# A change to a kernel

A Trainium2 kernel in Tile. Each change is traced through the code before it is run; then its result is given, and at the end why.

## The kernel

This version passes the check below. Parts that the changes do not touch are left out, as marked.

~~~python
import itertools
from contextlib import ExitStack
import concourse.bass as bass
import concourse.tile as tile
from concourse import mybir
from concourse.masks import make_identity
from concourse._compat import with_exitstack
F32 = mybir.dt.float32
I32 = mybir.dt.int32
BF16 = mybir.dt.bfloat16
U8 = mybir.dt.uint8
AF = mybir.ActivationFunctionType
ALU = mybir.AluOpType
AX = mybir.AxisListType
PSUM = bass.MemoryType.PSUM
DRAM = bass.MemoryType.DRAM
P = 128
N = 512
NT = N // P
D = 256
DK = D // P
H0, HO, T0 = 4, 64, 5
DI, DS, NH, HD = 512, 64, 8, 64
NC = DI // P
DIN = 2 * DI + 2 * DS + NH
# ... lines 26 to 31 stand in the diff
CH = 16
class Consts:
    pass
def setup_consts(nc, const):
    c = Consts()
    c.ident = const.tile([P, P], F32, name="ident")
    make_identity(nc, c.ident)
    c.mhalf = const.tile([P, 16], F32, name="mhalf")
    nc.gpsimd.memset(c.mhalf, -0.5)
    return c
def rstd_of(nc, small, c, var, n, eps, scale=1.0):
    ve = small.tile([P, n], F32, tag=f"ve{n}", name="ve")
    nc.gpsimd.tensor_scalar(ve, var, scale, eps, ALU.mult, ALU.add)
    rs = small.tile([P, n], F32, tag=f"rs{n}", name="rs")
    nc.gpsimd.tensor_tensor(rs, ve, c.mhalf[:, :n], ALU.pow)
    return rs
def layernorm(nc, small, c, dst, src, n):
    st = small.tile([P, n, 6], F32, tag=f"bnst{n}", name="bnst")
    mv = small.tile([P, n, 2], F32, tag=f"bnmv{n}", name="bnmv")
    for i in range(n):
        nc.vector.bn_stats(st[:, i, :], src[:, i, :])
        nc.vector.bn_aggr(mv[:, i, :], st[:, i, :])
    rs = rstd_of(nc, small, c, mv[:, :, 1], n, LN_EPS)
    for i in range(n):
        nc.vector.tensor_scalar(
            dst[:, i, :], src[:, i, :], mv[:, i, 0:1], rs[:, i : i + 1], ALU.subtract, ALU.mult
        )
def layers_per_batch(ctx, tc, c, a, X3, odd=None):
    nc = tc.nc
# ... lines 61 to 69 stand in the diff
        t = (pool or wp).tile([P, src.shape[0] // P, cols], F32, name=name)
        nc.sync.dma_start(out=t, in_=src.rearrange("(k p) c -> p k c", p=P))
        return t
    def load_row(src, name):
# ... lines 74 to 87 stand in the diff
    w0t = load_k(a.w0t, D, "w0t", wset)
    asrc = load_k(a.asrc, T0, "asrc", wset)
    adst = load_k(a.adst, T0, "adst", wset)
    bias0 = load_row(a.bias0, "bias0")
    gamma = load_row(a.gamma, "gamma")
    beta = load_row(a.beta, "beta")
    win = load_k(a.win, DIN, "win")
# ... lines 95 to 98 left out
    dcol = load_k(a.dcol, 1, "dcol")
    normw = load_k(a.normw, 1, "normw", wset)
    woutt = load_k(a.woutt, DI, "woutt", wset)
# ... lines 102 to 143 left out
    else:
# ... lines 145 to 151 left out
        ):
            for half in range(2):
                pw = score_weights0(vec, half, f"pwa{n}_{half}")
                for k in range(DK):
                    for to, f in places:
                        nc.vector.tensor_scalar(
                            sw0[:, k, to : to + H0].rearrange("p (j two) -> p j two", two=2)[:, :, half],
# ... lines 159 to 164 left out
        sgn0 = wp.tile([3 * H0, 1], F32, name="sgn0")
        nc.vector.memset(sgn0, 1.0)
        nc.vector.memset(sgn0[: 2 * H0], -1.0)
        sgn1 = wp.tile([3, 1], F32, name="sgn1")
        nc.vector.memset(sgn1, 1.0)
        nc.vector.memset(sgn1[:2], -1.0)
        neg1 = wp.tile([P, 1], F32, name="neg1")
# ... lines 172 to 184 stand in the diff
    nc.vector.tensor_scalar(convw, convw, 0.5, None, ALU.mult)
    nc.vector.tensor_scalar(convb, convb, 0.5, None, ALU.mult)
    aneg = wp.tile([P, NH], F32, name="aneg")
    nc.scalar.activation(aneg, alog, AF.Exp)
    nc.vector.tensor_scalar(aneg, aneg, -1.0, None, ALU.mult)
    wc = wp.tile([P, NC, D], F32, name="wc")
    for cc in range(NC):
        pw = bank(f"pwc{cc}")
        for k in range(DK):
            nc.tensor.matmul(
                pw[:, :D], woutt[:, k, cc * P : (cc + 1) * P], wlin[:, k, :],
                start=(k == 0), stop=(k == DK - 1),
            )
        nc.vector.tensor_scalar(wc[:, cc, :], pw[:, :D], normw[:, cc, :], None, ALU.mult)
    setup.close()
    io = ctx.enter_context(tc.tile_pool(name="io", bufs=2))
    one = ctx.enter_context(tc.tile_pool(name="one", bufs=1))
    two = ctx.enter_context(tc.tile_pool(name="two", bufs=2))
    def transposed(src, tag, name, pool):
        dst = one.tile([P, DK, N], F32, tag=tag, name=name)
        for k in range(DK):
            pt = bank(f"p{name}_{k}", pool)
# ... lines 207 to 223 left out
    def scores(w, msk, pbc, bias, pool, name):
        for it in range(NT):
            pw = bank(f"pw{name}_{it}", pool)
            nc.scalar.activation(pw, pbc, AF.Identity, bias=bias(it))
            nc.vector.copy_predicated(w[:, it, :], msk[:, it, :], pw)
    def softmax_T(w, wT, slope, sums, pool, name):
        mx = small.tile([P, NT], F32, tag=f"mx{slope}", name=f"mx{name}")
        for it in range(NT):
# ... lines 232 to 239 left out
        for it in range(NT):
# ... lines 241 to 244 left out
            pt = bank(f"pT{name}_{it}", pool)
# ... lines 246 to 252 left out
    def after0(b, state, x, o, hn):
        of = o.rearrange("p i d -> p (i d)")
# ... lines 255 to 259 left out
        mean = small.tile([P, G], F32, tag="mean", name=f"mean{b}")
        nc.vector.tensor_reduce(mean, og, AX.X, ALU.add)
        nc.vector.tensor_scalar(mean, mean, 1.0 / HO, None, ALU.mult)
        nc.vector.tensor_tensor(og, og, mean.unsqueeze(2).to_broadcast([P, G, HO]), ALU.subtract)
        yield
        sq = two.tile([P, NT, D], F32, tag="rowa", name=f"sq{b}")
        nc.scalar.activation(sq, o, AF.Square)
        vs = small.tile([P, G], F32, tag="vs", name=f"vs{b}")
        nc.vector.tensor_reduce(vs, sq.rearrange("p i (h e) -> p (i h) e", h=H0), AX.X, ALU.add)
        rs = rstd_of(nc, small, c, vs, G, 1e-6, scale=1.0 / HO)
        nc.vector.tensor_tensor(og, og, rs.unsqueeze(2).to_broadcast([P, G, HO]), ALU.mult)
        nc.gpsimd.tensor_tensor(o, o, gamma.unsqueeze(1).to_broadcast([P, NT, D]), ALU.mult)
        nc.gpsimd.tensor_tensor(x, x, o, ALU.add)
# ... lines 273 to 279 stand in the diff
        xn = two.tile([P, NT, D], F32, tag="rowa", name=f"xn{b}")
        layernorm(nc, small, c, xn, x, NT)
        nc.gpsimd.tensor_tensor(x, x, beta.unsqueeze(1).to_broadcast([P, NT, D]), ALU.add)
        msk = one.tile([P, T0 + 1, NT, N], U8, tag="msk", name=f"msk{b}")
        for t in range(T0 + 1):
            nc.vector.tensor_scalar(msk[:, t], adj, float(t), None, ALU.is_equal)
        msk1 = two.tile([P, NT, N], U8, tag="msk1", bufs=3, name=f"msk1_{b}")
        nc.vector.tensor_scalar(msk1, adj, 0.0, None, ALU.is_gt)
        yield
        xT = transposed(xn, "xT", f"xT{b}", psa)
        hn = one.tile([P, NT, D], F32, tag="hn", name=f"hn{b}")
        project(hn, xT, w0, f"hn{b}", psa)
        yield
        ed = one.tile([P, N], F32, tag="ed", name=f"ed{b}")
        esn = one.tile([P, NT, H0 * T0], F32, tag="esn", name=f"esn{b}")
# ... lines 295 to 299 left out
        for it in range(NT):
            for k in range(DK):
                nc.tensor.matmul(
                    pes[:, it * P : (it + 1) * P], xT[:, k, it * P : (it + 1) * P], was[:, k, :],
                    start=(k == 0), stop=(k == DK - 1),
                )
        nc.scalar.copy(esn, pes.rearrange("p (i r) -> p i r", i=NT)[:, :, : H0 * T0])
        yield
        sums = small.tile([P, H0, NT], F32, tag="sums", name=f"sums{b}")
        avT = two.tile([P, 2, N], F32, tag="rowa", name=f"avT{b}")
        for h in range(H0):
            w = two.tile([P, NT, N], F32, tag="w", name=f"w{b}_{h}")
            nc.vector.tensor_scalar(w, msk[:, 0], NEG, None, ALU.mult)
            for t in range(T0):
                r = T0 * h + t
                pbc = bank(f"pbe{b}_{r}", psa)
# ... lines 316 to 322 stand in the diff
            r0 = (h % 2) * HO
            pa = bank(f"pav{b}_{h}", psa)
            for j in range(NT):
                nc.tensor.matmul(
                    pa[r0 : r0 + HO, :], hn[:, j, h * HO : (h + 1) * HO], wT[:, j, :],
                    start=(j == 0), stop=(j == NT - 1),
                )
            nc.scalar.copy(avT[r0 : r0 + HO, h // 2, :], pa[r0 : r0 + HO, :])
            yield
        rinv = small.tile([P, NT, H0], F32, tag="rinv", name=f"rinv{b}")
        nc.vector.reciprocal(rinv, sums.rearrange("p h i -> p i h"))
        o = two.tile([P, NT, D], F32, tag="rowa", name=f"o{b}")
        for j in range(NT // 2):
            pt = bank(f"pavT{b}_{j}", psa)
# ... lines 337 to 353 left out
    def exponents(gT, sw, sgn, most, n, tag, name):
        pr = bank(f"pr{name}", psa)
        for k in range(DK):
            nc.tensor.matmul(pr[: 32 + 4 * n], sw[:, k, :], gT[:, k, :], start=(k == 0), stop=(k == DK - 1))
        nc.vector.tensor_reduce(most, pr[32 : 32 + 4 * n], AX.X, ALU.max)
        mx = small.tile([3 * n, 1], F32, tag=f"mx{tag}", name=f"mx{name}")
        nc.vector.tensor_tensor(mx, most[: 3 * n], sgn, ALU.mult)
        rows = one.tile([3 * n, N], F32, tag=f"rows{tag}", name=f"rows{name}")
        nc.scalar.activation(rows, pr[: 3 * n], AF.Exp, bias=mx)
        pc = bank(f"pc{name}", psa)
        for j in range(NT):
            nc.tensor.transpose(
                pc[:, j * 2 * n : (j + 1) * 2 * n], rows[: 2 * n, j * P : (j + 1) * P], c.ident[: 2 * n, : 2 * n]
            )
        cols = small.tile([P, NT, 2 * n], F32, tag=f"cols{tag}", name=f"cols{name}")
# ... lines 369 to 375 stand in the diff
        for j in range(NT):
            u = two.tile([P, N], F32, tag="u", name=f"u{name}_{j}")
            nc.scalar.activation(u, pb, AF.Relu, bias=neg1, scale=cols[:, j, h : h + 1])
# ... lines 379 to 385 stand in the diff
        xn = two.tile([P, NT, D], F32, tag="rowa", name=f"xn{b}")
        layernorm(nc, small, c, xn, x, NT)
        nc.gpsimd.tensor_tensor(x, x, beta.unsqueeze(1).to_broadcast([P, NT, D]), ALU.add)
        msk = one.tile([P, NT, N], BF16, tag="msk", name=f"msk{b}")
        nc.vector.tensor_scalar(msk, adj, 1.0, None, ALU.is_equal)
        sq = two.tile([P, NT, N], BF16, tag="w", name=f"sqa{b}")
        nc.scalar.activation(sq, adj, AF.Square, bias=neghalf, accum_out=chk[:, b : b + 1])
        yield
        xT = transposed(xn, "xT", f"xT{b}", psa)
# ... lines 395 to 401 stand in the diff
                nc.tensor.matmul(
                    pm[:, i * P : (i + 1) * P], msk[:, i, j * P : (j + 1) * P], identb, start=True, stop=True
                )
            nc.scalar.copy(adjT[:, j, :], pm)
            if j % 2:
                yield
        hn = one.tile([P, NT, D], F32, tag="hn", name=f"hn{b}")
        hb = one.tile([P, NT, H0, HO + 1], F32, tag="hb", name=f"hb{b}")
        for j in range(NT // 2):
            pp = bank(f"phn{b}_{j}", psa)
            for i in range(2):
                it = 2 * j + i
                for k in range(DK):
                    nc.tensor.matmul(
                        pp[:, i * D : (i + 1) * D], xT[:, k, it * P : (it + 1) * P], w0[:, k, :],
# ... lines 417 to 454 left out
    def mamba(b, state):
        x = state["x"]
        xm = two.tile([P, NT, D], F32, tag="row", bufs=1, name=f"xm{b}")
# ... lines 458 to 462 left out
        pd = bank(f"pdt{b}")
# ... lines 464 to 475 left out
        ee = small.tile([P, NT, NH], F32, tag="ee", name=f"ee{b}")
        nc.vector.scalar_tensor_tensor(ee, raw, -1.0, raw, ALU.mult, ALU.min)
        nc.scalar.activation(ee, ee, AF.Exp)
        u = small.tile([P, NT, NH], F32, tag="u", name=f"u{b}")
        nc.vector.tensor_scalar(u, ee, 2.0, None, ALU.add)
        nc.vector.reciprocal(u, u)
        nc.vector.tensor_tensor(u, u, ee, ALU.mult)
        u2 = small.tile([P, NT, NH], F32, tag="u2", name=f"u2{b}")
        nc.vector.tensor_tensor(u2, u, u, ALU.mult)
        q = small.tile([P, NT, NH], F32, tag="q", name=f"q{b}")
        nc.vector.tensor_scalar(q, u2, 2.0 / 17, None, ALU.mult)
        for m in (15, 13, 11, 9, 7, 5, 3):
            nc.vector.scalar_tensor_tensor(q, q, 2.0 / m, u2, ALU.add, ALU.mult)
# ... lines 489 to 511 stand in the diff
            for k in range(DK):
                nc.tensor.matmul(
# ... lines 514 to 529 stand in the diff
            nc.scalar.activation(
                acc, pz, AF.Identity, bias=convb[:, cc, :], scale=convw[:, cc, 3:4]
            )
            for k in range(2, -1, -1):
                s = 3 - k
                nc.vector.scalar_tensor_tensor(
                    acc[:, s:], pz[:, : N - s], convw[:, cc, k : k + 1], acc[:, s:], ALU.mult, ALU.add
                )
            nc.scalar.activation(pz, acc, AF.Tanh)
            if cc < NC:
# ... lines 540 to 558 stand in the diff
                nc.tensor.transpose(
                    px[:, cc * P : (cc + 1) * P], xh[:, cc, s * P : (s + 1) * P], c.ident
                )
            nc.vector.tensor_tensor(
                xdt[:, s, :].rearrange("p (h e) -> p h e", h=NH),
                px.rearrange("p (h e) -> p h e", h=NH),
                dt[:, s, :].unsqueeze(2).to_broadcast([P, NH, HD]),
# ... lines 566 to 613 stand in the diff
        yield
        for i in range(NT):
# ... lines 616 to 622 stand in the diff
                x[:, i, :], po[:, :D], rr[:, i : i + 1], x[:, i, :], ALU.mult, ALU.add
            )
        yield
    def after1(b, x, v):
        em = two.tile([P, NT, D], F32, tag="rowa", name=f"em{b}")
        nc.vector.tensor_scalar(em, v, 0.0, None, ALU.min)
        nc.scalar.activation(em, em, AF.Exp)
        vf, ef, xf = (t.rearrange("p i d -> p (i d)") for t in (v, em, x))
        nc.vector.scalar_tensor_tensor(vf, vf, 0.0, ef, ALU.max, ALU.add)
        nc.vector.scalar_tensor_tensor(xf, vf, -1.0, xf, ALU.add, ALU.add)
        nc.sync.dma_start(out=X3[:, b, :].rearrange("(i p) d -> p i d", p=P), in_=x)
        yield
    def attention1(b, state):
        x, msk1 = state["x"], state["msk1"]
        xg = two.tile([P, NT, D], F32, tag="rowa", name=f"xg{b}")
# ... lines 638 to 641 left out
        project(wh, gT, w1, f"wh{b}", psa)
        yield
        pfi = bank(f"pfi{b}")
        for it in range(NT):
# ... lines 646 to 649 left out
                )
        fi = small.tile([P, 2 * NT], F32, tag="fi", name=f"fi{b}")
        nc.vector.tensor_copy(fi, pfi[:, : 2 * NT])
        pfj = bank(f"pfj{b}")
        for k in range(DK):
            nc.tensor.matmul(
                pfj, wa[:, k, 1:2].to_broadcast([P, P]), gT[:, k, :], start=(k == 0), stop=(k == DK - 1)
# ... lines 657 to 663 stand in the diff
        yield from softmax_T(w, qT, 0.2, sum1, psa, f"v{b}")
        rinv1 = small.tile([P, NT], F32, tag="rinv1", name=f"rinv1_{b}")
        nc.vector.reciprocal(rinv1, sum1)
        v = two.tile([P, NT, D], F32, tag="rowa", name=f"ov{b}")
        for it in range(NT):
            po = bank(f"pov{b}_{it}")
            for j in range(NT):
                nc.tensor.matmul(
                    po[:, :D], qT[:, j, it * P : (it + 1) * P], wh[:, j, :],
                    start=(j == 0), stop=(j == NT - 1),
                )
            nc.vector.tensor_scalar(v[:, it, :], po[:, :D], rinv1[:, it : it + 1], None, ALU.mult)
        yield
        yield from after1(b, x, v)
    def plain1(b, state):
        x, adjT = state["x"], state["adjT"]
# ... lines 680 to 705 left out
        for it in range(NT):
            po = bank(f"pov{b}_{it}", psa)
# ... lines 708 to 737 left out
    if odd is not None:
# ... lines 739 to 746 left out
        nc.vector.tensor_reduce(fine[:, 1:2], chk, AX.X, ALU.min)
        nc.vector.tensor_tensor(fine[:, 0:1], fine[:, 0:1], fine[:, 1:2], ALU.mult)
        for most, n in ((mall0, H0), (mall1, 1)):
            pair = wp.tile([4 * n, n], F32, name=f"pair{n}")
            nc.vector.tensor_tensor(pair, c.ident[: 4 * n, 2 * n : 3 * n], c.ident[: 4 * n, 3 * n : 4 * n], ALU.add)
            pf = bank(f"pmost{n}")
            nc.tensor.matmul(pf[:nb, :n], most, pair, start=True, stop=True)
            low = wp.tile([nb, n], F32, name=f"low{n}")
            nc.vector.tensor_scalar(low, pf[:nb, :n], EXP_MAX, None, ALU.is_le)
            nc.vector.tensor_reduce(fine[:nb, 1:2], low, AX.X, ALU.min)
            nc.vector.tensor_tensor(fine[:, 0:1], fine[:, 0:1], fine[:, 1:2], ALU.mult)
        pf = bank("pfine")
        nc.tensor.matmul(pf[:1, :1], fine[:, 0:1], ones[:, 0:1], start=True, stop=True)
        nc.vector.tensor_scalar(odd, pf[:1, :1], P - 0.5, None, ALU.is_lt)
def recurrence(ctx, tc, c, a, X3, out):
# ... lines 762 to 768 stand in the diff
    ch = ctx.enter_context(tc.tile_pool(name="rc", bufs=2))
    small = ctx.enter_context(tc.tile_pool(name="rsm", bufs=2))
    psg = ctx.enter_context(tc.tile_pool(name="psg", bufs=3, space=PSUM))
    psx = ctx.enter_context(tc.tile_pool(name="psx", bufs=2, space=PSUM))
    wih = wp.tile([P, DK, Q, W], F32, name="wih")
    whh = wp.tile([P, DK, Q, W], F32, name="whh")
    bg = wp.tile([P, Q, W], F32, name="bg")
    bg2 = ch.tile([P, Q, W], F32, tag="x3", name="bg2")
    nc.vector.memset(wih[:, :, :, 4 * J :], 0.0)
    nc.vector.memset(whh[:, :, :, 4 * J :], 0.0)
    nc.vector.memset(bg, 0.0)
    nc.vector.memset(bg2, 0.0)
    order = (1, 0, 3, 2)
    for n, g in enumerate(order):
# ... lines 783 to 818 left out
    one = wp.tile([P, GB], F32, name="one")
# ... lines 820 to 833 left out
    NX = CH // 4
    def normalised(t0, out_):
        mv = small.tile([P, NX, 2], F32, tag="mv", name=f"mv{t0}")
        rs = [None]
        xs = []
        for n in range(NX):
            xt = xp_.tile([P, D], F32, tag=f"xt{n}", name=f"xt{t0}_{n}")
            nc.sync.dma_start(out=xt, in_=X3[t0 + 4 * n : t0 + 4 * n + 4].rearrange("t b d -> (t b) d"))
            xs.append(xt)
        def stats(n):
            bs = small.tile([P, 6], F32, tag="bs", name=f"bs{t0}_{n}")
            nc.vector.bn_stats(bs, xs[n])
            nc.vector.bn_aggr(mv[:, n, :], bs)
            if n == NX - 1:
                rs[0] = rstd_of(nc, small, c, mv[:, :, 1], NX, LN_EPS)
        def norm(n):
            nc.vector.tensor_scalar(
                xs[n], xs[n], mv[:, n, 0:1], rs[0][:, n : n + 1], ALU.subtract, ALU.mult
            )
        def turn(n):
            pt = psx.tile([P, DK, P], F32, tag="px", name=f"pxt{t0}_{n}")
# ... lines 855 to 866 stand in the diff
            nc.sync.dma_start(
                out=x3[q * GB : (q + 1) * GB],
                in_=X3[t0 : t0 + CH, :, q * J : (q + 1) * J].rearrange("t b j -> b t j"),
            )
        todo = []
        n = CH // 2
        for s in (slice(0, n), slice(n, CH)):
            r = R[:, t0 + s.start : t0 + s.stop, :]
            pf = pp[:, s.start : s.stop, :]
            pb = pp[:, s.start + 1 : s.stop + 1, :]
            m = gh[:, s, :]
            bc = [P, n, J]
            def one_(r=r, s=s):
                nc.vector.tensor_tensor(r, x3[:, s, :], hh[:, s, :], ALU.add)
            def two_(m=m, pf=pf):
                nc.vector.tensor_tensor(m, pf, fw.unsqueeze(1).to_broadcast(bc), ALU.mult)
            def three(r=r, m=m):
                nc.vector.tensor_tensor(r, r, m, ALU.add)
            def four(m=m, pb=pb):
                nc.vector.tensor_tensor(m, pb, bw.unsqueeze(1).to_broadcast(bc), ALU.mult)
            def five(r=r, m=m):
# ... lines 888 to 921 stand in the diff
        for t in range(T + 1):
            s = t % CH
            last = t == T
            if s == 0 and not last:
                t0 = t
                hh_was, gh_was, pp_was = hh, gh, pp
                hh = ch.tile([P, CH, J], F32, tag="hh", name=f"hh{t0}")
                gh = ch.tile([P, CH, J], F32, tag="gh", name=f"gh{t0}")
# ... lines 930 to 965 stand in the diff
                z = z2
            if t:
# ... lines 968 to 982 stand in the diff
        nc.vector.tensor_tensor(tot, pp[:, CH, :], bw, ALU.mult)
        step = min(32, T)
        for i, t0 in enumerate(range(0, T, step)):
            r = R[:, t0 : t0 + step, :]
            nc.vector.tensor_tensor(r, r, tot.unsqueeze(1).to_broadcast([P, step, J]), ALU.add)
            for q in range(Q):
                nc.sync.dma_start(
                    out=out[:, t0 : t0 + step, q * J : (q + 1) * J], in_=r[q * GB : (q + 1) * GB]
# ... lines 991 to 994 left out
def kernel_body(ctx: ExitStack, tc: tile.TileContext, a, out):
    nc = tc.nc
    nb = a.x.shape[0]
    const = ctx.enter_context(tc.tile_pool(name="const", bufs=1))
# ... lines 999 to 1001 left out
    odd = const.tile([1, 1], I32, name="odd")
# ... lines 1003 to 1069 left out
~~~

## The check

Each version is built for the chip and then run in the instruction-level simulator with its race detector on. The run must end, and the outputs must be finite and agree with the reference within bounds. A version can fail by a data race, a semaphore race, a deadlock, NaN or inf, wrong values, a read of memory that it has not written, or a refusal by the build. The simulator fills memory that was never written with NaN and refuses most reads of bytes that still belong to an earlier tile. Tile gives a tile its slot at its first write; tiles of one tag take their slots in the order in which the code first writes them, while other ready work may be reordered; a deadlock over slots is found when the kernel is built. The race detector takes semaphore waits and drains, with what follows from them, as order. Queue order serves between TensorE's matmuls and transposes, except in the row-tile case below; on another engine it does not order a compute instruction's write after an earlier compute instruction's read, whatever the distance. It also counts as data races, when nothing orders them, two engines on one PSUM bank and 32-partition quadrant, reads included; two matmuls from different row tiles of one tiling mode into one bank and quadrant; and two Pool instructions in which different Q7 cores both read or both write the same 16 partitions, the cores being counted from each operand's start partition. A wait on an engine's compute instruction covers its earlier compute instructions. Most reads of SBUF or PSUM bytes last written under another tensor's name are refused, padding included.

## Change 1, to the kernel above

~~~diff
--- before.py
+++ after.py
@@ -26,6 +26,7 @@
 NEG = -1.0e9
 LN_EPS = 1e-5
 MIN_F32 = -3.0e38
+LOW = -1.0e30
 TINY, HUGE = 1.0e-25, 1.0e37
 EXP_MAX = 80.0
 GB = 32
@@ -61,9 +62,8 @@
     nb = a.x.shape[0]
     wp = ctx.enter_context(tc.tile_pool(name="wp", bufs=1))
     small = ctx.enter_context(tc.tile_pool(name="small", bufs=3))
-    psw = ctx.enter_context(tc.tile_pool(name="psw", bufs=2 if odd is not None else 3, space=PSUM))
-    psa = ctx.enter_context(tc.tile_pool(name="psa", bufs=3 if odd is not None else 2, space=PSUM))
-    psr = ctx.enter_context(tc.tile_pool(name="psr", bufs=3, space=PSUM))
+    psa = ctx.enter_context(tc.tile_pool(name="psa", bufs=3, space=PSUM))
+    psr = ctx.enter_context(tc.tile_pool(name="psr", bufs=5, space=PSUM))
     def bank(name, pool=psr):
         return pool.tile([P, 512], F32, tag="bank", name=name)
     def load_k(src, cols, name, pool=None):
@@ -74,14 +74,36 @@
         t = wp.tile([P, src.shape[1]], F32, name=name)
         nc.sync.dma_start(out=t, in_=src.to_broadcast([P, src.shape[1]]))
         return t
-    tri = wp.tile([P, 512], F32, name="tri")
-    nc.gpsimd.memset(tri, 1.0)
-    nc.gpsimd.affine_select(
-        tri, tri, pattern=[[1, 512]], base=0, channel_multiplier=-1,
-        compare_op=ALU.is_ge, fill=0.0,
-    )
+    tri = wp.tile([P, P], F32, name="tri")
+    late = wp.tile([P, P], F32, name="late")
     ones = wp.tile([P, P], F32, name="ones")
     nc.gpsimd.memset(ones, 1.0)
+    nc.gpsimd.affine_select(
+        tri, ones, pattern=[[1, P]], base=0, channel_multiplier=-1, compare_op=ALU.is_ge, fill=0.0,
+    )
+    nc.vector.tensor_tensor(late, ones, tri, ALU.subtract)
+    masked = wp.tile([P, P], BF16, name="masked")
+    nc.vector.tensor_scalar(masked, late, LOW, None, ALU.mult)
+    identb = wp.tile([P, P], BF16, name="identb")
+    nc.vector.tensor_copy(identb, c.ident)
+    lane = wp.tile([P, 32], F32, name="lane")
+    nc.vector.tensor_reduce(lane, c.ident.rearrange("p (i k) -> p k i", k=32), AX.X, ALU.add)
+    low = wp.tile([P, 1], F32, name="low")
+    high = wp.tile([P, 1], F32, name="high")
+    nhigh = wp.tile([P, 1], F32, name="nhigh")
+    nc.vector.tensor_reduce(low, lane[:, :NH], AX.X, ALU.add)
+    nc.vector.tensor_reduce(high, lane[:, NH : 2 * NH], AX.X, ALU.add)
+    nc.vector.tensor_scalar(nhigh, high, -1.0, None, ALU.mult)
+    ofhead = wp.tile([P, NH], F32, name="ofhead")
+    nc.vector.tensor_tensor(ofhead, lane[:, :NH], lane[:, NH : 2 * NH], ALU.add)
+    ofpair = wp.tile([P, NC], F32, name="ofpair")
+    nc.vector.tensor_reduce(ofpair, lane[:, :NH].rearrange("p (c two) -> p c two", two=2), AX.X, ALU.add)
+    odd_ = wp.tile([P, 2], F32, name="odd_")
+    nc.vector.tensor_reduce(odd_, lane[:, :NH].rearrange("p (c two) -> p two c", two=2), AX.X, ALU.add)
+    halves = wp.tile([P, 2, DS], F32, name="halves")
+    nc.vector.tensor_copy(halves, odd_.unsqueeze(2).to_broadcast([P, 2, DS]))
+    quart = wp.tile([P, 1], F32, name="quart")
+    nc.vector.tensor_copy(quart, lane[:, 0:1])
     setup = ExitStack()
     wset = setup.enter_context(tc.tile_pool(name="wset", bufs=1))
     w0 = load_k(a.w0, D, "w0")
@@ -172,13 +194,11 @@
         nc.vector.memset(neg1, -1.0)
         neghalf = wp.tile([P, 1], F32, name="neghalf")
         nc.vector.memset(neghalf, -0.5)
-        identb = wp.tile([P, P], BF16, name="identb")
-        nc.vector.tensor_copy(identb, c.ident)
         sall = wp.tile([P, nb, H0 + 1, NT], F32, name="sall")
         chk = wp.tile([P, nb], F32, name="chk")
         mall0 = wp.tile([4 * H0, nb], F32, name="mall0")
         mall1 = wp.tile([4, nb], F32, name="mall1")
-    da = wp.tile([P, NT, P], F32, name="da")
+    da = wp.tile([P, NT, 32], F32, name="da")
     nc.gpsimd.memset(da, 0.0)
     for k in range(DK):
         nc.vector.tensor_scalar(win[:, k, 0:DI], win[:, k, 0:DI], 0.5, None, ALU.mult)
@@ -273,7 +293,7 @@
         state["x"] = x
         yield
     def attention0(b, state):
-        adj = io.tile([P, NT, N], I32, tag="adj", name=f"adj{b}")
+        adj = io.tile([P, NT, N], I32, tag="adj", bufs=1, name=f"adj{b}")
         nc.sync.dma_start(out=adj, in_=a.adj[b].rearrange("(i p) j -> p i j", p=P))
         x = io.tile([P, NT, D], F32, tag="x", bufs=3, name=f"x{b}")
         nc.sync.dma_start(out=x, in_=a.x[b].rearrange("(i p) d -> p i d", p=P))
@@ -316,7 +336,7 @@
                 nc.tensor.matmul(
                     pbc, c.ident[:, r : r + 1].to_broadcast([P, P]), ed, start=True, stop=True
                 )
-                scores(w, msk[:, t + 1], pbc, lambda it: esn[:, it, r : r + 1], psw, f"{b}_{r}")
+                scores(w, msk[:, t + 1], pbc, lambda it: esn[:, it, r : r + 1], psa, f"{b}_{r}")
                 yield
             wT = two.tile([P, NT, N], F32, tag="wT", name=f"wT{b}_{h}")
             yield from softmax_T(w, wT, 0.01, sums[:, h, :], psa, f"{b}_{h}")
@@ -369,7 +389,7 @@
         nc.vector.tensor_copy(cols.rearrange("p j r -> p (j r)"), pc[:, : NT * 2 * n])
         return rows, cols
     def weighted(rows, cols, n, h, adjT, name):
-        pb = bank(f"pb{name}", psw)
+        pb = bank(f"pb{name}", psa)
         r = 2 * n + h
         nc.tensor.matmul(pb, c.ident[: 3 * n, r : r + 1].to_broadcast([3 * n, P]), rows, start=True, stop=True)
         w = two.tile([P, NT, N], F32, tag="w", name=f"w{name}")
@@ -379,7 +399,7 @@
             nc.vector.scalar_tensor_tensor(w[:, j, :], u, 1.0, adjT[:, j, :], ALU.add, ALU.mult)
         return w
     def plain0(b, state):
-        adj = io.tile([P, NT, N], I32, tag="adj", name=f"adj{b}")
+        adj = io.tile([P, NT, N], I32, tag="adj", bufs=1, name=f"adj{b}")
         nc.sync.dma_start(out=adj, in_=a.adj[b].rearrange("(i p) j -> p i j", p=P))
         x = io.tile([P, NT, D], F32, tag="x", bufs=3, name=f"x{b}")
         nc.sync.dma_start(out=x, in_=a.x[b].rearrange("(i p) d -> p i d", p=P))
@@ -395,7 +415,7 @@
         yield
         rows, cols = exponents(xT, sw0, sgn0, mall0[:, b : b + 1], H0, "0", f"a{b}")
         yield
-        adjT = two.tile([P, NT, N], BF16, tag="adjT", bufs=3, name=f"adjT{b}")
+        adjT = two.tile([P, NT, N], U8, tag="adjT", bufs=3, name=f"adjT{b}")
         for j in range(NT):
             pm = bank(f"pm{b}_{j}", psa)
             for i in range(NT):
@@ -489,23 +509,35 @@
         nc.vector.scalar_tensor_tensor(q, q, 2.0, u, ALU.add, ALU.mult)
         dt = small.tile([P, NT, NH], F32, tag="dt", name=f"dt{b}")
         nc.vector.scalar_tensor_tensor(dt, raw, 0.0, q, ALU.max, ALU.add)
-        nc.vector.tensor_tensor(da[:, :, :NH], dt, aneg.unsqueeze(1).to_broadcast([P, NT, NH]), ALU.mult)
+        nc.vector.tensor_tensor(
+            da[:, :, : 2 * NH].rearrange("p i (two h) -> p i two h", two=2),
+            dt.unsqueeze(2).to_broadcast([P, NT, 2, NH]),
+            aneg.unsqueeze(1).unsqueeze(1).to_broadcast([P, NT, 2, NH]), ALU.mult,
+        )
         yield
         pcs = bank(f"pcs{b}")
-        for s in range(NT):
-            nc.tensor.matmul(
-                pcs[:, s * P :], da[:, s, :], tri[:, : N - s * P],
-                start=(s == 0), stop=(s == NT - 1),
-            )
-        csT = one.tile([P, N], F32, tag="csT", name=f"csT{b}")
-        nc.scalar.copy(csT, pcs)
-        pcn = bank(f"pcn{b}")
-        for s in range(NT):
-            nc.tensor.transpose(
-                pcn[:, s * NH : (s + 1) * NH], csT[:NH, s * P : (s + 1) * P], c.ident[:NH, :NH]
-            )
-        cs = small.tile([P, NT, NH], F32, tag="cs", name=f"cs{b}")
-        nc.vector.tensor_copy(cs.rearrange("p i h -> p (i h)"), pcn[:, : NT * NH])
+        for i in range(NT):
+            nc.tensor.matmul(pcs[32 * i : 32 * (i + 1), :P], da[:, i, :], tri, start=True, stop=True)
+        lhs = one.tile([P, P], F32, tag="lhs", name=f"lhs{b}")
+        nc.vector.tensor_scalar(lhs, pcs[:, :P], nhigh, low, ALU.mult, ALU.add)
+        rl = one.tile([P, P], F32, tag="rl", name=f"rl{b}")
+        nc.vector.tensor_scalar(rl, pcs[:, :P], low, high, ALU.mult, ALU.add)
+        ec = one.tile([P, P], F32, tag="ec", name=f"ec{b}")
+        nc.scalar.activation(ec, pcs[:, :P], AF.Exp)
+        pdc = bank(f"pdc{b}")
+        nc.tensor.matmul(pdc[:, : NT * NH], late, da[:, :, :NH], start=True, stop=True)
+        nc.tensor.matmul(pdc[:, NT * NH : 2 * NT * NH], ones, da[:, :, :NH], start=True, stop=True)
+        dec = small.tile([P, 2, NT, NH], F32, tag="dec", name=f"dec{b}")
+        nc.scalar.activation(dec.rearrange("p a i h -> p (a i h)"), pdc[:, : 2 * NT * NH], AF.Exp)
+        yield
+        rhs = one.tile([P, NH, P], F32, tag="rhs", name=f"rhs{b}")
+        nc.vector.tensor_tensor(
+            rhs, rl.unsqueeze(1).to_broadcast([P, NH, P]), ofhead.unsqueeze(2).to_broadcast([P, NH, P]), ALU.mult
+        )
+        ecp = one.tile([P, NC, P], F32, tag="ecp", name=f"ecp{b}")
+        nc.gpsimd.tensor_tensor(
+            ecp, ec.unsqueeze(1).to_broadcast([P, NC, P]), ofpair.unsqueeze(2).to_broadcast([P, NC, P]), ALU.mult
+        )
         yield
         def channels(col, name):
             pz = bank(name)
@@ -514,16 +546,16 @@
                     pz, win[:, k, col : col + P], mT[:, k, :], start=(k == 0), stop=(k == DK - 1)
                 )
             return pz
-        zs = two.tile([P, NC, N], F32, tag="wide", bufs=4, name=f"zs{b}")
+        zs = two.tile([P, NC, N], F32, tag="wide", bufs=4 if odd is not None else 3, name=f"zs{b}")
         for cc in range(NC):
             pz = channels(cc * P, f"pz{b}_{cc}")
             th = two.tile([P, N], F32, tag="th", name=f"thz{b}_{cc}")
             nc.scalar.activation(th, pz, AF.Tanh)
             nc.vector.scalar_tensor_tensor(zs[:, cc, :], th, 1.0, pz, ALU.add, ALU.mult)
             yield
-        xh = two.tile([P, NC, N], F32, tag="wide", bufs=4, name=f"xh{b}")
+        xh = two.tile([P, NC, N], F32, tag="wide", bufs=4 if odd is not None else 3, name=f"xh{b}")
         bT = one.tile([DS, N], F32, tag="bT", name=f"bT{b}")
-        cT = one.tile([DS, N], F32, tag="cT", name=f"cT{b}")
+        cT = one.tile([P, N], F32, tag="cT", name=f"cT{b}")
         for cc in range(NC + 1):
             pz = channels(DI + cc * P, f"px{b}_{cc}")
             acc = two.tile([P, N], F32, tag="acc", name=f"acc{b}_{cc}")
@@ -540,19 +572,10 @@
                 nc.vector.scalar_tensor_tensor(xh[:, cc, :], pz, 1.0, acc, ALU.add, ALU.mult)
             else:
                 nc.vector.scalar_tensor_tensor(bT, pz[:DS], 1.0, acc[:DS], ALU.add, ALU.mult)
-                nc.vector.scalar_tensor_tensor(cT, pz[DS:], 1.0, acc[DS:], ALU.add, ALU.mult)
+                nc.vector.scalar_tensor_tensor(cT[:DS], pz[DS:], 1.0, acc[DS:], ALU.add, ALU.mult)
+                nc.vector.scalar_tensor_tensor(cT[DS:], pz[DS:], 1.0, acc[DS:], ALU.add, ALU.mult)
             yield
-        off = [sum(N - j * P for j in range(s)) for s in range(NT + 1)]
-        cb = one.tile([P, off[NT]], F32, tag="cb", name=f"cb{b}")
-        for s in range(NT):
-            pb = bank(f"pcb{b}_{s}")
-            n = N - s * P
-            nc.tensor.matmul(
-                pb[:, :n], bT[:, s * P : (s + 1) * P], cT[:, s * P :], start=True, stop=True
-            )
-            nc.vector.tensor_tensor(cb[:, off[s] : off[s + 1]], pb[:, :n], tri[:, :n], ALU.mult)
-        yield
-        xdt = two.tile([P, NT, DI], F32, tag="wide", bufs=4, name=f"xdt{b}")
+        xdt = two.tile([P, NT, DI], F32, tag="wide", bufs=4 if odd is not None else 3, name=f"xdt{b}")
         for s in range(NT):
             px = bank(f"pxd{b}_{s}")
             for cc in range(NC):
@@ -566,48 +589,117 @@
                 ALU.mult,
             )
         yield
-        def decayed(h):
-            pb = bank(f"pbc{b}_{h}")
-            nc.tensor.matmul(pb, c.ident[:, h : h + 1].to_broadcast([P, P]), csT, start=True, stop=True)
-            g = two.tile([P, off[NT]], F32, tag="g", bufs=3, name=f"g{b}_{h}")
-            for s in range(NT):
-                nc.vector.tensor_scalar(
-                    g[:, off[s] : off[s + 1]], pb[:, s * P :], cs[:, s, h : h + 1], 0.0,
-                    ALU.subtract, ALU.min,
-                )
-            nc.scalar.activation(g, g, AF.Exp)
-            nc.gpsimd.tensor_tensor(g, g, cb, ALU.mult)
+        pbn = bank(f"pbn{b}")
+        for i in range(NT - 1):
+            nc.tensor.transpose(pbn[:, i * DS : (i + 1) * DS], bT[:, i * P : (i + 1) * P], c.ident[:DS, :DS])
+        bn = one.tile([P, NT - 1, 2, DS], F32, tag="bn", name=f"bn{b}")
+        nc.scalar.copy(
+            bn, pbn[:, : (NT - 1) * DS].rearrange("p (i n) -> p i n", n=DS).unsqueeze(2).to_broadcast([P, NT - 1, 2, DS])
+        )
+        xdd = one.tile([P, NT - 1, DI], F32, tag="xdd", name=f"xdd{b}")
+        for i in range(NT - 1):
+            nc.gpsimd.tensor_tensor(
+                xdd[:, i, :].rearrange("p (h e) -> p h e", h=NH), xdt[:, i, :].rearrange("p (h e) -> p h e", h=NH),
+                dec[:, 0, i, :].unsqueeze(2).to_broadcast([P, NH, HD]), ALU.mult,
+            )
+        yield
+        came = one.tile([P, NT - 1, DI], F32, tag="came", name=f"came{b}")
+        for i in range(NT - 1):
+            pst = bank(f"pst{b}_{i}")
+            nc.tensor.matmul(pst, bn[:, i].rearrange("p two n -> p (two n)"), xdd[:, i, :], start=True, stop=True)
+            if i == 0:
+                nc.scalar.copy(came[:, 0, :], pst)
+            else:
+                nc.vector.tensor_tensor(
+                    came[:, i, :].rearrange("p (h e) -> p h e", h=NH),
+                    came[:, i - 1, :].rearrange("p (h e) -> p h e", h=NH),
+                    dec[:, 1, i, :].unsqueeze(2).to_broadcast([P, NH, HD]), ALU.mult,
+                )
+                nc.vector.tensor_tensor(came[:, i, :], came[:, i, :], pst, ALU.add)
+            yield
+        ce = one.tile([P, NT - 1, NC, P], F32, tag="ce", name=f"ce{b}")
+        for i in range(1, NT):
+            pe = bank(f"pe{b}_{i}")
+            nc.tensor.matmul(
+                pe, halves[32 * i : 32 * (i + 1)].rearrange("p two n -> p (two n)"),
+                ecp[32 * i : 32 * (i + 1)].rearrange("p c l -> p (c l)"), start=True, stop=True,
+            )
+            nc.vector.tensor_tensor(
+                ce[:, i - 1], pe.rearrange("p (c l) -> p c l", c=NC),
+                cT[:, i * P : (i + 1) * P].unsqueeze(1).to_broadcast([P, NC, P]), ALU.mult,
+            )
+        yield
+        pcb = bank(f"pcb{b}")
+        for i in range(NT):
+            nc.tensor.matmul(
+                pcb[:, i * P : (i + 1) * P], bT[:, i * P : (i + 1) * P], cT[:DS, i * P : (i + 1) * P],
+                start=True, stop=True,
+            )
+        def decayed(q, j):
+            g = two.tile([P, 2, 4, P], F32, tag="g", name=f"g{b}_{q}_{j}")
+            pds = [bank(f"pd{b}_{q}_{i}") for i in (2 * j, 2 * j + 1)]
+            for pd in pds:
+                nc.tensor.matmul(pd, identb, masked.unsqueeze(1).to_broadcast([P, 4, P]), start=True, stop=False)
+            for i, pd in zip((2 * j, 2 * j + 1), pds):
+                nc.tensor.matmul(
+                    pd, lhs[32 * i : 32 * (i + 1)],
+                    rhs[32 * i : 32 * (i + 1), 4 * q : 4 * (q + 1), :].rearrange("p h l -> p (h l)"),
+                    start=False, stop=True,
+                )
+            for i, pd in enumerate(pds):
+                nc.scalar.activation(g[:, i].rearrange("p h l -> p (h l)"), pd, AF.Exp)
+            nc.vector.tensor_tensor(
+                g, g,
+                pcb[:, 2 * j * P : 2 * (j + 1) * P].rearrange("p (i l) -> p i l", i=2).unsqueeze(2).to_broadcast([P, 2, 4, P]),
+                ALU.mult,
+            )
             return g
-        yT = two.tile([P, NC, N], F32, tag="wide", bufs=4, name=f"yT{b}")
-        ahead = [decayed(h) for h in range(2)]
-        yield
-        for cc in range(NC):
-            py = bank(f"py{b}_{cc}")
-            for i in range(2):
-                h = 2 * cc + i
-                if h + 2 < NH:
-                    ahead.append(decayed(h + 2))
-                g = ahead.pop(0)
-                for s in range(NT):
-                    nc.tensor.matmul(
-                        py[i * HD : (i + 1) * HD, s * P :],
-                        xdt[:, s, h * HD : (h + 1) * HD], g[:, off[s] : off[s + 1]],
-                        start=(s == 0), stop=(s == NT - 1),
-                    )
-                yield
-            y = yT[:, cc, :]
-            nc.vector.scalar_tensor_tensor(y, xh[:, cc, :], dcol[:, cc, :], py, ALU.mult, ALU.add)
+        todo = [(q, j) for q in range(2) for j in range(NT // 2)]
+        def finish(cc, py):
+            y = xh[:, cc, :]
+            nc.vector.scalar_tensor_tensor(y, y, dcol[:, cc, :], py, ALU.mult, ALU.add)
             nc.gpsimd.tensor_tensor(y, y, zs[:, cc, :], ALU.mult)
             nc.scalar.activation(zs[:, cc, :], y, AF.Square)
-        yield
+        ahead = [decayed(*todo[0])]
+        yield
+        for n, (q, j) in enumerate(todo):
+            if n + 1 < len(todo):
+                ahead.append(decayed(*todo[n + 1]))
+                yield
+            g = ahead.pop(0)
+            if j == 0:
+                pys = [bank(f"py{b}_{2 * q + m}") for m in range(2)]
+            for i in range(2 * j, 2 * j + 2):
+                for k in range(4):
+                    h, r = 4 * q + k, k % 2
+                    nc.tensor.matmul(
+                        pys[k // 2][r * HD : (r + 1) * HD, i * P : (i + 1) * P],
+                        xdt[:, i, h * HD : (h + 1) * HD], g[:, i - 2 * j, k, :],
+                        start=(i == 0), stop=False,
+                    )
+            for i in range(max(1, 2 * j), 2 * j + 2):
+                for k in range(4):
+                    h, r = 4 * q + k, k % 2
+                    nc.tensor.matmul(
+                        pys[k // 2][r * HD : (r + 1) * HD, i * P : (i + 1) * P],
+                        came[r * DS : (r + 1) * DS, i - 1, h * HD : (h + 1) * HD],
+                        ce[r * DS : (r + 1) * DS, i - 1, h // 2, :],
+                        start=False, stop=(i == NT - 1),
+                    )
+            yield
+            if j == 0:
+                continue
+            for m, py in enumerate(pys):
+                finish(2 * q + m, py)
+            yield
         pss = bank(f"pss{b}")
         for cc in range(NC):
-            nc.tensor.matmul(pss, ones, zs[:, cc, :], start=(cc == 0), stop=(cc == NC - 1))
-        ssr = small.tile([1, N], F32, tag="ssr", name=f"ssr{b}", bufs=1)
-        nc.scalar.copy(ssr, pss[0:1, :])
-        pst = bank(f"pst{b}")
+            nc.tensor.matmul(pss[32 * cc : 32 * (cc + 1), :], ones[:, :32], zs[:, cc, :], start=True, stop=True)
+        ssr = one.tile([P, N], F32, tag="ssr", name=f"ssr{b}")
+        nc.scalar.copy(ssr, pss)
+        pst = bank(f"psc{b}")
         for i in range(NT):
-            nc.tensor.transpose(pst[:, i : i + 1], ssr[:, i * P : (i + 1) * P], c.ident[:1, :1])
+            nc.tensor.matmul(pst[:, i : i + 1], ssr[:, i * P : (i + 1) * P], quart, start=True, stop=True)
         ssc = small.tile([P, NT], F32, tag="ssc", name=f"ssc{b}")
         nc.vector.tensor_copy(ssc, pst[:, :NT])
         rr = rstd_of(nc, small, c, ssc, NT, 1e-5, scale=1.0 / DI)
@@ -616,7 +708,7 @@
             po = bank(f"po{b}_{i}")
             for cc in range(NC):
                 nc.tensor.matmul(
-                    po[:, :D], yT[:, cc, i * P : (i + 1) * P], wc[:, cc, :],
+                    po[:, :D], xh[:, cc, i * P : (i + 1) * P], wc[:, cc, :],
                     start=(cc == 0), stop=(cc == NC - 1),
                 )
             nc.vector.scalar_tensor_tensor(
@@ -657,7 +749,7 @@
             )
         w = two.tile([P, NT, N], F32, tag="w", name=f"v{b}")
         nc.vector.tensor_scalar(w, msk1, 1.0, -NEG, ALU.subtract, ALU.mult)
-        scores(w, msk1, pfj, lambda it: fi[:, 2 * it : 2 * it + 1], psw, f"v{b}")
+        scores(w, msk1, pfj, lambda it: fi[:, 2 * it : 2 * it + 1], psa, f"v{b}")
         yield
         sum1 = small.tile([P, NT], F32, tag="sum1", name=f"sum1_{b}")
         qT = two.tile([P, NT, N], F32, tag="wT", name=f"qT{b}")
@@ -762,7 +854,8 @@
     nc = tc.nc
     T = X3.shape[0]
     Q, J = 4, 64
-    W = 4 * J + 2
+    WA, WB = 3 * J, J + 2
+    W = WA + WB
     wp = ctx.enter_context(tc.tile_pool(name="rw", bufs=1))
     xp_ = ctx.enter_context(tc.tile_pool(name="rx", bufs=2))
     st = ctx.enter_context(tc.tile_pool(name="rs", bufs=3))
@@ -855,12 +948,9 @@
             for k in range(DK):
                 nc.tensor.transpose(pt[:, k, :], xs[n][:, k * P : (k + 1) * P], c.ident)
             xT = xp_.tile([P, DK, P], F32, tag=f"xT{n}", name=f"xTr{t0}_{n}")
-            nc.scalar.copy(xT, pt)
             out_[n] = xT
-        return (
-            [lambda n=n: stats(n) for n in range(NX)],
-            [lambda n=n: (norm(n), turn(n)) for n in range(NX)],
-        )
+            return lambda: nc.scalar.copy(xT, pt)
+        return tuple([lambda f=f, n=n: f(n) for n in range(NX)] for f in (stats, norm, turn))
     def results(t0, hh, gh, pp):
         x3 = ch.tile([P, CH, J], F32, tag="x3", name=f"x3_{t0}")
         for q in range(Q):
@@ -888,34 +978,40 @@
                 nc.vector.tensor_tensor(r, r, m, ALU.subtract)
             todo += [one_, two_, three, four, five]
         return todo
+    PARTS = ((0, WA, "pga"), (WA, W, "pgb"))
+    def opened(t):
+        pg = [psg.tile([P, e - s], F32, tag=tag, name=f"{tag}{t}") for s, e, tag in PARTS]
+        for (s, e, _), p in zip(PARTS, pg):
+            for q in range(Q):
+                nc.tensor.matmul(p[q * GB : (q + 1) * GB, :], one, bg[:, q, s:e], start=True, stop=False)
+        return pg
+    def add_to(pg, x, w, stop):
+        for (s, e, _), p in zip(PARTS, pg):
+            for k in range(DK):
+                for q in range(Q):
+                    nc.tensor.matmul(
+                        p[q * GB : (q + 1) * GB, :], x[:, k, :], w[:, k, q, s:e],
+                        start=False, stop=(stop and k == DK - 1),
+                    )
     def x_part(t, xT):
-        pg = psg.tile([P, W], F32, tag="pg", name=f"pg{t}")
-        for q in range(Q):
-            nc.tensor.matmul(pg[q * GB : (q + 1) * GB, :], one, bg[:, q, :], start=True, stop=False)
+        pg = opened(t)
         r = (t % 4) * GB
-        for k in range(DK):
-            for q in range(Q):
-                nc.tensor.matmul(
-                    pg[q * GB : (q + 1) * GB, :], xT[:, k, r : r + GB], wih[:, k, q, :],
-                    start=False, stop=(t == 0 and k == DK - 1),
-                )
+        add_to(pg, xT[:, :, r : r + GB], wih, t == 0)
         return pg
-    def h_part(pg, h):
-        for k in range(DK):
-            for q in range(Q):
-                nc.tensor.matmul(
-                    pg[q * GB : (q + 1) * GB, :], h[:, k, :], whh[:, k, q, :],
-                    start=False, stop=(k == DK - 1),
-                )
+    def blocks(z, n):
+        return bass.AP(tensor=z.tensor, offset=z.offset, ap=[list(z.ap[0]), [n * J, 2], [1, J]])
     with tc.manual_schedule(engines={mybir.EngineType.PE, mybir.EngineType.DVE, mybir.EngineType.Activation}):
         xT = [None] * NX
-        for f in itertools.chain(*normalised(0, xT)):
+        stats, norms, turns = normalised(0, xT)
+        for f in stats + norms:
             f()
+        for f in turns:
+            f()()
         nxt = [None] * NX
-        extra = []
+        extra, turning = [], {}
         pg = x_part(0, xT[0])
         z = st.tile([P, 5 * J], F32, tag="z", name="z0")
-        nc.vector.memset(z[:, 2 * J : 3 * J], 0.0)
+        nc.vector.memset(z[:, :J], 0.0)
         pp = ch.tile([P, CH + 1, J], F32, tag="pp", name="pp0")
         nc.vector.memset(pp[:, 0, :], 0.0)
         h = hh = gh = None
@@ -930,36 +1026,35 @@
                 if t:
                     xT, nxt = nxt, [None] * NX
                     pp = ch.tile([P, CH + 1, J], F32, tag="pp", name=f"pp{t0}")
-                assert not extra
-                stats, norms = normalised(t0 + CH, nxt) if t0 + CH < T else ([], [])
+                assert not extra and not turning
+                stats, norms, turns = normalised(t0 + CH, nxt) if t0 + CH < T else ([], [], [])
                 more = results(t0 - CH, hh_was, gh_was, pp_was) if t else []
-                extra = stats + more[:2]
-                extra += [
-                    (lambda fs=fs: [f() for f in fs])
-                    for fs in itertools.zip_longest(norms, more[2:6], fillvalue=lambda: None)
-                ]
-                extra += more[6:]
+                both = [lambda fs=norms[n : n + 2]: [f() for f in fs] for n in range(0, len(norms), 2)]
+                extra = stats + more[:3] + both[:1] + more[3:4] + both[1:] + more[4:]
+                turning = {CH - NX - 1 + n: f for n, f in enumerate(turns)}
             if last:
-                pg = psg.tile([P, W], F32, tag="pg", name="pg_last")
-                for q in range(Q):
-                    nc.tensor.matmul(pg[q * GB : (q + 1) * GB, :], one, bg[:, q, :], start=True, stop=False)
+                pg = opened("last")
             if t:
-                h_part(pg, h)
-            pg_now = pg
+                add_to(pg, h, whh, True)
+            pga, pgb = pg
             if not last:
                 if t + 1 < T:
                     pg = x_part(t + 1, (xT if s + 1 < CH else nxt)[(s + 1) % CH // 4])
-                nc.scalar.activation(
-                    bass.AP(tensor=z.tensor, offset=z.offset, ap=[list(z.ap[0]), [3 * J, 2], [1, 2 * J]]),
-                    pg_now[:, : 4 * J].rearrange("p (a b) -> p a b", a=2), AF.Tanh,
-                )
+                turned = turning.pop(s)() if s in turning else None
+                nc.scalar.activation(z[:, J : 4 * J], pga, AF.Tanh)
+                nc.scalar.activation(z[:, 4 * J :], pgb[:, :J], AF.Tanh)
                 ab = st.tile([P, 2 * J], F32, tag="ab", name=f"ab{t}")
-                nc.vector.scalar_tensor_tensor(ab, z[:, : 2 * J], 1.0, z[:, 2 * J : 4 * J], ALU.add, ALU.mult)
+                nc.vector.scalar_tensor_tensor(
+                    ab.rearrange("p (a b) -> p a b", a=2), z[:, J : 3 * J].rearrange("p (a b) -> p a b", a=2),
+                    1.0, blocks(z, 3), ALU.add, ALU.mult,
+                )
                 z2 = st.tile([P, 5 * J], F32, tag="z", name=f"z{t + 1}")
-                cell = z2[:, 2 * J : 3 * J]
+                cell = z2[:, :J]
                 nc.vector.scalar_tensor_tensor(cell, ab[:, :J], 0.5, ab[:, J:], ALU.mult, ALU.add)
                 tc_ = st.tile([P, J], F32, tag="tc", name=f"tc{t}")
                 nc.scalar.activation(tc_, cell, AF.Tanh, scale=0.5)
+                if turned:
+                    turned()
                 nc.vector.scalar_tensor_tensor(hh[:, s, :], z[:, 4 * J :], 1.0, tc_, ALU.add, ALU.mult)
                 h = st.tile([P, DK, GB], F32, tag="h", name=f"h{t}")
                 nc.vector.transpose(h.rearrange("p k b -> p (k b)"), hh[:, s, :])
@@ -968,15 +1063,15 @@
                 i = (t - 1) % CH
                 g_, p_, h_ = (gh_was, pp_was, hh_was) if s == 0 and not last else (gh, pp, hh)
                 nc.vector.scalar_tensor_tensor(
-                    g_[:, i, :], pg_now[:, 4 * J : 4 * J + 1].to_broadcast([P, J]), 0.0, h_[:, i, :],
+                    g_[:, i, :], pgb[:, J : J + 1].to_broadcast([P, J]), 0.0, h_[:, i, :],
                     ALU.is_gt, ALU.mult,
                 )
                 nc.vector.tensor_tensor(p_[:, i + 1, :], p_[:, i, :], g_[:, i, :], ALU.add)
                 if s == 0 and not last:
                     nc.vector.tensor_copy(pp[:, 0, :], p_[:, CH, :])
-            if extra and s > 0:
+            if extra:
                 extra.pop(0)()
-        assert not extra
+        assert not extra and not turning
         for f in results(T - CH, hh, gh, pp):
             f()
         tot = wp.tile([P, J], F32, name="tot")
~~~

### Trace

1. Hunks, in order.
- `LOW` added.
- PSUM pool `psw` removed; `psa` 3 bufs, `psr` 5 bufs, tag "bank".
- New constants: `tri` now [P,P], `late`, `masked`, `lane`, `low`, `high`, `nhigh`, `ofhead`, `ofpair`, `odd_`, `halves`, `quart`; `identb` moves to both paths.
- `da` shrinks to [P,NT,32].
- `adj` gets `bufs=1`; `scores` and `weighted` move from `psw` to `psa`; `adjT` becomes U8.
- Cumulative sum per chunk: `pcs`, `pdc`, `lhs`, `rl`, `ec`, `dec`, `rhs`, `ecp`.
- "wide" has 4 or 3 bufs; `cT` has 128 partitions, written twice.
- Chunked scan: `pbn`, `bn`, `xdd`, `came`, `pe`, `ce`, `pcb`, `decayed`, `pys`; `yT` is replaced by `xh`.
- Sum of squares through `pss`, `ssr`, `quart`.
- Recurrence: `pg` splits into tags "pga" (192 columns) and "pgb" (66); `z` is laid out anew; the `xT` copy is deferred; `extra` is reordered.

2. PSUM totals. Layers: 3 + 5 = 8 banks. Recurrence: `psg` has 3 bufs × 2 tags = 6 banks, `psx` tag "px" 2 banks of 1 KiB tiles, 8 in all. Both reach the limit exactly, unless left-out lines add a tag.

3. Slots of `psa` in `attention0`: `pbc` stays live over four `pw` tiles from the same 3 slots, so two rotate and one batch alone makes progress. `mamba` in `psr`: at n=0, `pcb` (1), `pys` (2) and the `pds` of the next `decayed` (2) make 5. The `pds` are freed by `nc.scalar.activation(g[:, i]..., pd, AF.Exp)`, which needs a "g" slot out of 2. g0 is read by the n=0 matmuls into `pys`. `decayed(todo[1])` takes g1, and `decayed(todo[2])` needs g0, whose readers were issued earlier. At n=2 the new `pys` follow `finish` of n=1. No cycle within one batch. The driver that interleaves batches is left out, and `attention1` holds `pfj` from `psr` only up to its `yield`.

4. "wide": `zs`, `xh`, `xdt` are the three live tiles now that `yT` is gone, which fits 3 bufs.

5. `pcs`: `pcs[32*i : 32*(i+1), :P]` with `da[:, i, :]` [128,32] are column tiles, K=128, outputs at partitions 0, 32, 64, 96. All four quadrants are written, columns 0..127, and only `pcs[:, :P]` is read. `da` columns 16..31 come from the memset, so those rows are 0 and `ec` is 1 there. DVE and ACT both read `pcs`, one tile and one bank; Tile serializes two engines within a tile.

6. `pdc`: two `start=True` matmuls into columns 0..31 and 32..63. The second clears bits only, and nothing accumulates, so the data of the first stays. Values: `late[p,j]` = 1 for p > j gives the decay to chunk end; `ones` gives the chunk total. Both exponents are at most 0.

7. `decayed`, (q,j)=(0,0): `pds` are two tiles for i=0 and i=1. First matmul: full 128 rows, writes `masked`. Second: `lhs[0:32]` into `pds[0]`, `lhs[32:64]` into `pds[1]`. Do two row tiles meet in a bank? Each small row tile has its own bank, and its partner in that bank is a 128-row matmul, another tiling mode. The comprehension `for i in (2 * j, 2 * j + 1)` gives separate banks on the last trip (1,1) too, rows 64..95 and 96..127. Values: rows 0..7 contribute 1 × cs[l,h], rows 8..15 contribute −cs[s,h] × 1, so exp(cs[l] − cs[s] + mask), with −1e30 giving 0.

8. `pe`, i=1..3: row tiles at 32, 64, 96, each `bank(f"pe{b}_{i}")` a tile of its own, released after the DVE read. A reused slot waits on that read, which waited on the matmul. `pcb`: four matmuls with `bT[:, ...]` and `cT[:DS, ...]`, all rows 0..63, a single row tile.

9. `cT[:DS]` is written from `pz[DS:]` and `acc[DS:]`, the same form as the old line; `cT[DS:]` stays on partitions 64..127. One PSUM input and one SBUF input each. Both halves are written before `ce` reads them.

10. The `pys` matmuls, q=0, j=0. First loop, i=0,1, K=128: k=0 → `pys[0][0:64]`, k=1 → `pys[0][64:128]`, k=2 → `pys[1][0:64]`, k=3 → `pys[1][64:128]`. `start=(i == 0)` clears the bank's bits on those two quadrants; i=1 overwrites fresh columns 128..255. The Trainium skill, "PSUM — Partial Sum Buffer", states that groups in different quadrants of a bank are independent, so k=1 leaves k=0's bits alone.
Second loop, i=1: `came[r*DS:(r+1)*DS]` is a 64-row tile at row 64r, and the output starts at partition 64r. Do two row tiles share a bank and quadrant? In `pys[0]`, row tile 0 writes quadrants 0 and 1, row tile 64 writes quadrants 2 and 3. The row index and the output half are both `r`, so a quadrant only ever sees one 64-row tile. For j=1, i=2,3, the mapping is unchanged. The check counts bank and quadrant together, so these pairs are disjoint. The same page quotes a stricter vendor statement, per bank, but measures the collision per bank × quadrant. `stop` falls on i=3 for each half.

11. State: `came[:,0]` = B₀ᵀ·xdd₀, duplicated on both halves by `bn`. `came[:,i]` = `came[:,i-1]` × total decay of chunk i + own term. `halves[p, two, n]` as stationary picks row parity, and `ecp` picks the pair, so `pe[(r,n),(c,l)]` = exp cs of head 2c+r. `ce[r half, i-1, h//2]` with r = k%2 = h%2 agrees.

12. Pool instructions: `ecp`, `xdd`, `tri` and `finish` all use operands from partition 0 over 128 partitions, so each core keeps its 16 partitions. `da` is one tile across batches, with its reads tracked by Tile.

13. `pss`: quadrant cc holds the sum for channel block cc; `quart` is 1 at partitions 0, 32, 64, 96, which adds the four. `pst[:, :NT]` is fully written.

14. Recurrence values. Old `z`: [g0,g1,cell,g2,g3]; `ab` = (g0+1)·cell, (g1+1)·g2. New: [cell,g0,g1,g2,g3]; `z[:, J:3J]` against `blocks(z, 3)` = columns 0 and 3J, so cell and g2. `pgb[:, :J]` is column 192..255 = g3, and `pgb[:, J]` is column 256 = 4J. All match, and W is still 258.

15. Recurrence order. `extra` has 4 + 3 + 1 + 1 + 1 + 6 = 16 entries for s=0..15, popped from s=0. Stats run at s=0..3, `more[0]` at 4; `three`, `four`, `five` keep their order, `gh_was[15]` is written at s=0 before use. Norms run at s=7 and 9 (first chunk: 4, 5); `turning` keys are 11..14. `nxt[0]` is copied at s=11 and read at s=15. "px" tiles are copied within their step. Last chunk: 10 entries, no turns. Both asserts hold. `opened("last")` replaces `pg`, with `add_to(pg, h, whh, True)` closing it. "pga" has at most two live of three.

16. SBUF per partition in pool `one`: new `rhs` 4, `xdd` 6, `came` 6, `ce` 6, `ssr` 2, `ecp` 2, `bn` 1.5, `lhs`/`rl`/`ec` 1.5 = 29 KiB. Freed: `cb` 5, `csT` 2, "g" 15 → 8, `adj` 8, `adjT` 6 or "wide" 8, `tri`/`da` 3, about 31 KiB. Net growth is near zero. `nc.scalar.copy(adjT[:, j, :], pm)` writes exact 0/1 values as U8 into SBUF.

17. No certain fault was met. The riskiest new access is the 64-row matmuls into `pys`, closed by `r` indexing both `came[r * DS : ...]` and `pys[k // 2][r * HD : ...]`. Possible faults, ranked: a slot deadlock from five `psr` banks or three `psa` banks shared between interleaved batches, whose driver is left out; a race report on `pys`; a space refusal. The version is expected to pass.

Verdict before the run: it passes the check (chance of passing: 62 in 100).

### Result

The version passed the check.

## Why change 1 passed

A near version failed with a data race:

~~~text
PsumBankConflict: PSUM bank conflict (core 0): PE WRITE(pd0_0_0_1030) and the earlier PE WRITE(pd0_0_0_1030) both use PSUM bank 5, partitions 0-31, and nothing orders them: the earlier instruction is PE instruction #344 and engine PE is only synchronized with PE instructions through #335. PSUM collision: two Tensor Engine matmuls from different row tiles (stationary operands at SBUF partitions 0 and 32, tiling mode 32x128) write the same PSUM bank quadrant (partitions 0-127 and 0-127) without ordering. The PE array runs different row tiles of one tiling mode concurrently; on trn2 this is NRT error 1004 (PSUM_COLLISION) at 4 or more fp32 columns per matmul and silently wrong sums at 1-2 colum [cut]
~~~

From that version to this one (the hunks that bear on the fault; 4 others are left out):

~~~diff
--- before.py
+++ after.py
@@ -637,52 +636,61 @@
                 start=True, stop=True,
             )
-        def decayed(cc):
-            g = two.tile([P, NT, 2, P], F32, tag="g", name=f"g{b}_{cc}")
-            pds = [bank(f"pd{b}_{cc}_{j}") for j in range(NT // 2)]
+        def decayed(q, j):
+            g = two.tile([P, 2, 4, P], F32, tag="g", name=f"g{b}_{q}_{j}")
+            pds = [bank(f"pd{b}_{q}_{i}") for i in (2 * j, 2 * j + 1)]
             for pd in pds:
                 nc.tensor.matmul(pd, identb, masked.unsqueeze(1).to_broadcast([P, 4, P]), start=True, stop=False)
-            for i in (0, 2, 1, 3):
-                n = (i % 2) * 2 * P
+            for i, pd in zip((2 * j, 2 * j + 1), pds):
                 nc.tensor.matmul(
-                    pds[i // 2][:, n : n + 2 * P], lhs[32 * i : 32 * (i + 1)],
-                    rhs[32 * i : 32 * (i + 1), 2 * cc : 2 * cc + 2, :].rearrange("p h l -> p (h l)"),
-                    start=False, stop=(i % 2 == 1),
-                )
-            for j, pd in enumerate(pds):
-                nc.scalar.activation(g[:, 2 * j : 2 * j + 2].rearrange("p i h l -> p (i h l)"), pd, AF.Exp)
+                    pd, lhs[32 * i : 32 * (i + 1)],
+                    rhs[32 * i : 32 * (i + 1), 4 * q : 4 * (q + 1), :].rearrange("p h l -> p (h l)"),
+                    start=False, stop=True,
+                )
+            for i, pd in enumerate(pds):
+                nc.scalar.activation(g[:, i].rearrange("p h l -> p (h l)"), pd, AF.Exp)
             nc.vector.tensor_tensor(
-                g, g, pcb.rearrange("p (i l) -> p i l", i=NT).unsqueeze(2).to_broadcast([P, NT, 2, P]), ALU.mult
+                g, g,
+                pcb[:, 2 * j * P : 2 * (j + 1) * P].rearrange("p (i l) -> p i l", i=2).unsqueeze(2).to_broadcast([P, 2, 4, P]),
+                ALU.mult,
             )
             return g
-        ahead = [decayed(0)]
-        yield
-        for cc in range(NC):
-            if cc + 1 < NC:
-                ahead.append(decayed(cc + 1))
-                yield
-            g = ahead.pop(0)
-            py = bank(f"py{b}_{cc}")
-            for i in range(NT):
-                for k in range(2):
-                    h = 2 * cc + k
-                    nc.tensor.matmul(
-                        py[k * HD : (k + 1) * HD, i * P : (i + 1) * P],
-                        xdt[:, i, h * HD : (h + 1) * HD], g[:, i, k, :],
-                        start=(i == 0), stop=(i == 0),
-                    )
-            for i in range(1, NT):
-                for k in range(2):
-                    h = 2 * cc + k
-                    nc.tensor.matmul(
-                        py[k * HD : (k + 1) * HD, i * P : (i + 1) * P],
-                        came[k * DS : (k + 1) * DS, i - 1, h * HD : (h + 1) * HD], ce[k * DS : (k + 1) * DS, i - 1, cc, :],
-                        start=False, stop=True,
-                    )
-            yield
+        todo = [(q, j) for q in range(2) for j in range(NT // 2)]
+        def finish(cc, py):
             y = xh[:, cc, :]
             nc.vector.scalar_tensor_tensor(y, y, dcol[:, cc, :], py, ALU.mult, ALU.add)
             nc.gpsimd.tensor_tensor(y, y, zs[:, cc, :], ALU.mult)
             nc.scalar.activation(zs[:, cc, :], y, AF.Square)
-        yield
+        ahead = [decayed(*todo[0])]
+        yield
+        for n, (q, j) in enumerate(todo):
+            if n + 1 < len(todo):
+                ahead.append(decayed(*todo[n + 1]))
+                yield
+            g = ahead.pop(0)
+            if j == 0:
+                pys = [bank(f"py{b}_{2 * q + m}") for m in range(2)]
+            for i in range(2 * j, 2 * j + 2):
+                for k in range(4):
+                    h, r = 4 * q + k, k % 2
+                    nc.tensor.matmul(
+                        pys[k // 2][r * HD : (r + 1) * HD, i * P : (i + 1) * P],
+                        xdt[:, i, h * HD : (h + 1) * HD], g[:, i - 2 * j, k, :],
+                        start=(i == 0), stop=False,
+                    )
+            for i in range(max(1, 2 * j), 2 * j + 2):
+                for k in range(4):
+                    h, r = 4 * q + k, k % 2
+                    nc.tensor.matmul(
+                        pys[k // 2][r * HD : (r + 1) * HD, i * P : (i + 1) * P],
+                        came[r * DS : (r + 1) * DS, i - 1, h * HD : (h + 1) * HD],
+                        ce[r * DS : (r + 1) * DS, i - 1, h // 2, :],
+                        start=False, stop=(i == NT - 1),
+                    )
+            yield
+            if j == 0:
+                continue
+            for m, py in enumerate(pys):
+                finish(2 * q + m, py)
+            yield
         pss = bank(f"pss{b}")
         for cc in range(NC):
~~~

The weak point is `decayed`, where the second matmul uses 32-row stationary operands `lhs[32 * i : 32 * (i + 1)]`. The near version wrote them into `pds[i // 2][:, n : n + 2 * P]`, so i=0 and i=1 shared `pds[0]` at columns 0..255 and 256..511, all 128 partitions. The message names that pair: tile `pd0_0_0_1030`, "stationary operands at SBUF partitions 0 and 32, tiling mode 32x128", bank 5. The order `(0, 2, 1, 3)` put another matmul between them but no wait.

The rule, from the message and the check: matmuls of different row tiles in one tiling mode must not write one bank and quadrant unordered, whatever the columns. The Trainium skill, "PSUM — Partial Sum Buffer", reports the same collision measured on trn2.

This version keeps it right with `for i, pd in zip((2 * j, 2 * j + 1), pds)`: one row tile per PSUM tile, four heads filling 512 columns. The bank's other writer is the 128-row `identb` matmul, another tiling mode.

The 64-row matmuls into `pys` share a bank but not a quadrant, since `r` indexes both `came` and the output half. The same skill page quotes a stricter per-bank vendor statement; on a chip this is not run, and the simulator pass does not settle it.

The trace in hindsight. Step 7 decided it: each 32-row tile has its own `pds` bank; step 10 closed `pys` by quadrant.

Step 3 says `pfj` is held "only up to its `yield`" as if brief; that is true, through four `pw` tiles. Step 16 lists "`adjT` 6 or "wide" 8" correctly, but "about 31 KiB" holds only for the `adjT` path: 5+2+7+8+6+3 = 31; the other gives 33, and `tri`/`da` frees 1.5+1.5. Its sums also leave out the old `ssr` tile in `small`, which the change removes, and the new constants in `wp` such as `late`, `masked` and `halves`.

Steps 2, 3 and 16 rested on left-out lines (further PSUM tags, the batch driver, other tiles). The build settles the slot deadlock and the space doubt; the run settles the `pys` race report, for the checker only.

To carry over. When a change slices a matmul's stationary operand at partitions 32i or 64i, list for each such matmul its PSUM tile and output quadrants; two different row tiles of one tiling mode with no wait or explicit drain between them need separate banks or, for the check, disjoint quadrants, since disjoint columns or an interleaved issue order do not separate them.
